# A change to a kernel

A Trainium2 kernel in raw Bass. Each change is traced through the code before it is run; then its result is given, and at the end why.

## The inputs

From the reference program:

~~~python
kernel_name = 'mk_seq_postln_d1_jaxref_r8_65ff3b'
~~~

The reference program's inputs, by name, type and shape:

~~~text
L0_attn_hidden_states: float32 [2, 1024, 128]
L0_attn_Wq: float32 [128, 128]
L0_attn_bq: float32 [128]
L0_attn_Wk: float32 [128, 128]
L0_attn_bk: float32 [128]
L0_attn_Wv: float32 [128, 128]
L0_attn_bv: float32 [128]
L0_ffn_ln1_g: float32 [128]
L0_ffn_ln1_b: float32 [128]
L0_ffn_ln2_g: float32 [128]
L0_ffn_ln2_b: float32 [128]
L0_ffn_wq: float32 [128, 128]
L0_ffn_bq: float32 [128]
L0_ffn_wk: float32 [128, 128]
L0_ffn_bk: float32 [128]
L0_ffn_wv: float32 [128, 128]
L0_ffn_bv: float32 [128]
L0_ffn_wo: float32 [128, 128]
L0_ffn_bo: float32 [128]
L0_ffn_gate_w: float32 [128, 8]
L0_ffn_gate_b: float32 [8]
L0_ffn_w1: float32 [8, 128, 512]
L0_ffn_b1: float32 [8, 512]
L0_ffn_w2: float32 [8, 512, 128]
L0_ffn_b2: float32 [8, 128]
~~~

## The kernel

This version passes the check below. Parts that the changes do not touch are left out, as marked.

~~~python
from contextlib import ExitStack
import numpy as np
import concourse.bass as bass
from concourse import mybir
ALU = mybir.AluOpType
ACT = mybir.ActivationFunctionType
AX_X = mybir.AxisListType.X
F32 = mybir.dt.float32
I32 = mybir.dt.int32
BF16 = mybir.dt.bfloat16
P = 128
B, SEQ, HS = 2, 1024, 128
H, D = 16, 8
BLK = 64
TT = SEQ // P
G = B * TT
E, F = 8, 512
FC = F // P
PAIRS = H // 2
UNITS = B * PAIRS
SLOTS = G + E
UB = 4
ROW = HS + 1
ROUND = 4
MOE_ORDER = [("w1", 0), ("w1", 1), ("w1", 2), ("w2", 0), ("w1", 3), ("w2", 1), ("w2", 2), ("w2", 3)]
W2_AT, B2_AT, B1_AT = F, F + FC * HS, F + FC * HS + HS
WEXP = B1_AT + FC
SLOT = 64
MROW = 6 * D
SCALE = float(np.float32(1.0 / np.sqrt(D)))
EPS = 1e-5
ROOT_STEPS = 3
HI, MID, LO = (0, 0), (3, 1), (5, 2)
AGAIN = ((0, 1, 0), (0, 2, 0), (0, 4, 3), (1, 3, 0), (1, 5, 0), (1, 4, 1))
def block_col(i):
    return BLK * {0: 0, SEQ // BLK - 1: 1, 1: SEQ // BLK - 1}.get(i, i)
def mm(bank, rows, col, left, right):
    return dict(bank=bank, rows=rows, col=col, left=left, right=right)
ALL, LOW, UPP = (0, P), (0, BLK), (BLK, P)
class Layer:
    pass
def full_layer():
    L = Layer()
    L.slots = 4 * TT
# ... lines 45 to 63 left out
def block_layer():
    L = Layer()
    L.slots = 13
# ... lines 67 to 88 left out
    def single(j, col):
        return [mm(0, LOW, col, (block_col(2 * j + 2), BLK), (j * P + BLK, BLK)),
                mm(0, UPP, col, (block_col(2 * j - 1), BLK), (j * P, BLK))]
    def single_v(h, e, j, col):
        q0, q1 = j * P, j * P + BLK
        return [(h, q0 // 512, e, (col, BLK), "upp", block_col(2 * j - 1) // P, q0 % 512),
                (h, q1 // 512, e, (col, BLK), "low", block_col(2 * j + 2) // P, q1 % 512)]
# ... lines 96 to 154 left out
def mark_ends(L):
    flat = [(g, i, m[:2]) for g, gr in enumerate(L.av_groups) for i, m in enumerate(gr["mms"])]
    first, last = {}, {}
    for g, i, key in flat:
        first.setdefault(key, (g, i))
        last[key] = (g, i)
    for g, gr in enumerate(L.av_groups):
        gr["mms"] = [m + (first[m[:2]] == (g, i), last[m[:2]] == (g, i)) for i, m in enumerate(gr["mms"])]
    return L
def unit_acts(L, li):
    S, acts = L.slots, []
    for u in range(UNITS):
        acts += [(u * S + e, 0, "EXP", u, e) for e in range(len(L.exp_tiles))]
        t0 = (u - 1) * S - L.lead
        acts += [(t0 + s, 1, "MAX", u, m) for m, s in enumerate(L.max_slot)]
        acts += [(u * S + s, 2, "AV", u, g) for g, s in enumerate(L.av_slot)]
        acts += [(u * S + L.av_slot[-1], 3, "OE", u, 0)]
        acts += [(t0 + S + L.at["MT"], 4, "MT", u, 0), ((u + 1) * S + L.at["OT"], 5, "OT", u, 0)]
        acts += [((u - 1) * S + L.at["V"], 8, "V", u, 0)]
        acts += [(t0 - L.at["K"], 6, "K", u, 0), (t0 - L.at["Q"], 7, "Q", u, 0)]
    return [(t, p, kind, li, u, k) for t, p, kind, u, k in acts]
QKV_STEPS = [("XT", 0, 0), ("XT", 1, 2)] + [("PJ", t, 3 + t) for t in range(TT)] + \
    [("PART", (0, 0), 8), ("PART", (0, 1), 9), ("PART", (1, 0), 11), ("PART", (0, 2), 12), ("LO", (0, 0), 14),
     ("LO", (0, 1), 15), ("PART", (1, 1), 13), ("PART", (1, 2), 16), ("LO", (1, 0), 18), ("LO", (1, 1), 19)]
NORM_STEPS = [("RES", 0, 0)] + [("SUM", (0, i), 2 + i) for i in range(TT // 2)] + [("ROOT", 0, 5)] + \
    [("SCALE", (0, i), 8 + i) for i in range(TT // 2)] + [("SUM", (1, i), 10 + i) for i in range(TT // 2)] + \
    [("ROOT", 1, 14)] + [("SCALE", (1, i), 16 + i) for i in range(TT // 2)] + [("AFFINE", 0, 18), ("AFFINE", 1, 19)]
POST_STEPS = [("CT", 0, 0), ("CT", 1, 2), ("WO", 0, 4), ("WO", 1, 6)] + \
    [("SUM", (0, i), 8 + i) for i in range(TT // 2)] + [("ROOT", 0, 12)] + \
    [("SCALE", (0, i), 14 + i) for i in range(TT // 2)] + [("AFFINE", 0, 16), ("AFFINE", 1, 18), ("NT", 0, 20),
                                                           ("NT", 1, 22), ("GATE", 0, 24)]
def between(steps, li, b, t0, pace):
    return [(t0 + pace * t, 9, kind, li, b, k) for kind, k, t in steps]
def plan(layers):
    A, F = layers
    RA, RF = 4, 3
    t_f = UNITS * A.slots * RA + 40
    acts = [(RA * a[0],) + a[1:] for a in unit_acts(A, 0)]
    acts += [(t_f + RF * a[0],) + a[1:] for a in unit_acts(F, 1)]
    acts += between(QKV_STEPS, 0, 1, -12 * RA, 6)
    half = PAIRS * A.slots * RA
    acts += between(NORM_STEPS, 1, 0, half + 20 * RA, 4)
    acts += between(QKV_STEPS, 1, 0, half + 40 * RA, 5)
    acts += between(NORM_STEPS, 1, 1, t_f + 12 * RF, 10)
    acts += between(QKV_STEPS, 1, 1, t_f + 80 * RF, 9)
    acts += between(POST_STEPS, 2, 0, t_f + (UNITS - 1) * F.slots * RF - 16 * RF, 5)
    acts += between(POST_STEPS, 2, 1, t_f + (UNITS + 2) * F.slots * RF, 1)
    acts.sort()
    for kind in ("K", "Q", "MAX", "MT", "EXP", "AV", "OE", "OT", "V"):
        mine = [a[3:] for a in acts if a[2] == kind]
        assert mine == sorted(mine)
    shared, before = {}, None
    for _, _, kind, li, u, k in acts:
        if kind in ("K", "Q", "MT", "OT", "XT", "PJ", "CT", "WO", "NT", "GATE"):
            shared[kind, li, u, k] = before
            before = (kind, li, u, k)
    parts, start, rounds = [], -10 ** 9, 2
    for L, r, t0 in ((A, RA, 0), (F, RF, t_f)):
        lo, span = t0 + r * L.cut, r * UB * L.slots
        parts.append((start, lo, 0))
        body = [a for a in acts if lo <= a[0] < lo + span]
        for i in range(1, rounds):
            again = [(t + i * span, p, kind, li, u + i * UB, x) for t, p, kind, li, u, x in body]
            assert again == [a for a in acts if lo + i * span <= a[0] < lo + (i + 1) * span]
            first = [a[2:] for a in body if a[2:] in shared][0]
            assert shared[first][0] == shared[again[[a[2:] for a in body].index(first)][2:]][0]
        parts.append((lo, lo + span, rounds))
        start = lo + rounds * span
    parts.append((start, 10 ** 9, 0))
    return [([a[2:] for a in acts if lo <= a[0] < hi], rounds) for lo, hi, rounds in parts], shared
def build(nc, x, Wq, bq, Wk, bk, Wv, bv, ln1_g, ln1_b, ln2_g, ln2_b, fwq, fbq, fwk, fbk, fwv, fbv, fwo, fbo,
          gate_w, gate_b, w1, b1, w2, b2, out):
    LAYERS = [mark_ends(block_layer()), mark_ends(full_layer())]
    PARTS, SHARED = plan(LAYERS)
    with ExitStack() as ctx:
        def sb(name, shape, dt=F32):
            return ctx.enter_context(nc.sbuf_tensor(name, shape, dt))
        def pb(name, shape, dt=F32):
            return ctx.enter_context(nc.psum_tensor(name, shape, dt))
        def sem(name):
            return ctx.enter_context(nc.semaphore(name))
        X = sb("X", [P, G, HS])
        X1 = sb("X1", [P, G, HS])
        CTX = sb("CTX", [P, TT, B, H * D])
        XT = sb("XT", [P, G * P])
        QKV = sb("QKV", [P, G, 2 * HS])
        VST = sb("VST", [P, TT, B, H * D])
        QK = sb("QK", [P, 2, TT, B, H, SLOT], BF16)
        WQKV = sb("WQKV", [P, 3 * HS])
        WF = sb("WF", [P, 3 * HS])
        BIAS = sb("BIAS", [P, 2, 3 * HS])
        WO = sb("WO", [P, HS])
        GW = sb("GW", [P, E])
        ROWS = sb("ROWS", [P, 5, HS])
        GB = sb("GB", [P, E])
        B1R = sb("B1R", [E * FC, P])
        IDF = sb("IDF", [P, P])
        IDB = sb("IDB", [P, P], BF16)
        QT = [sb(f"QT{i}", [P, SEQ], BF16) for i in range(UB)]
        KT = [sb(f"KT{i}", [P, 2, SEQ], BF16) for i in range(UB)]
        VB = [sb(f"VB{i}", [P, 3, TT, 2, 32]) for i in range(2)]
        PR = sb("PR", [P, 13, 512])
        NM = [sb(f"NM{i}", [P, 2 * TT]) for i in range(2)]
        NR = [sb(f"NR{i}", [P, 2 * TT]) for i in range(2)]
        MS = [sb(f"MS{i}", [P, 2, 3, TT], BF16) for i in range(2)]
        MT = [sb(f"MT{i}", [6 * TT, P], BF16) for i in range(2)]
        OS = sb("OS", [P, 512])
        WRAW = OS[:, 0:3 * HS].rearrange("p (i c) -> p i c", i=3)
        RS = sb("RS", [P, 2 * TT])
        ST = sb("ST", [P, G, 6])
        MV = sb("MV", [P, G, 2])
        VE = sb("VE", [P, G])
        SD = sb("SD", [P, G])
        RD = sb("RD", [P, G])
        NR2 = sb("NR2", [P, G])
        LG = sb("LG", [P, G, E])
        LE = sb("LE", [P, G, E])
        LM = sb("LM", [P, G])
        OH = sb("OH", [P, G, E])
        RANK = sb("RANK", [P, E])
        PREF = sb("PREF", [P, G, E])
        CUM = [sb(f"CUM{i}", [P, G, E]) for i in range(2)]
        TOT = sb("TOT", [P, G, E])
        TL = sb("TL", [P, E])
        EN = [sb(f"EN{i}", [P, E]) for i in range(2)]
        S128 = sb("S128", [P, E])
        POSF = sb("POSF", [P, G])
        POS = sb("POS", [P, G], mybir.dt.uint32)
        EJF = sb("EJF", [P, SLOTS])
        EJ = sb("EJ", [P, SLOTS], mybir.dt.int32)
        CMP = sb("CMP", [P, SLOTS, E])
        JC = sb("JC", [P, SLOTS])
        KC = sb("KC", [P, G])
        TRI = sb("TRI", [P, P])
        ONES = sb("ONES", [P, P])
        free = QK[:].rearrange("p w t b h s -> p (w t b h s)").bitcast(F32)
        WA = free[:, 0:E * WEXP].rearrange("p (e w) -> p e w", e=E)
        o = E * WEXP
        XSB = free[:, o:o + SLOTS * ROW].rearrange("p (s n) -> p s n", n=ROW)
        o += SLOTS * ROW
        WC = [free[:, o + i * WEXP:o + (i + 1) * WEXP] for i in range(3)] + \
            [PR[:, 0:3, :].rearrange("p a b -> p (a b)")[:, 0:WEXP]]
        o += 3 * WEXP
        YT = [free[:, o + i * HS:o + (i + 1) * HS] for i in range(ROUND)]
        HT = [PR[:, i, :] for i in (3, 4, 5, 12)]
        XST = PR[:, 6:6 + SLOTS // 4, :].rearrange("p a b -> p (a b)")
        IDS = sb("IDS", [P, SLOTS], mybir.dt.uint32)
        SPARE = sb("SPARE", [P, ROUND])
        ID1 = [sb(f"ID1{i}", [P, 1], mybir.dt.uint32) for i in range(ROUND)]
        MOE = CTX[:].rearrange("p t b c -> p (t b) c")
        ZERO = PR[:].rearrange("p a b -> p (a b)")[:, 0:8 * ROW]
        XS = nc.dram_tensor("sorted_rows", (SLOTS * P, ROW), F32).ap()
        YS = nc.dram_tensor("results", (ROUND * P + G * P, HS), F32).ap()
        HN2 = QKV[:].rearrange("p g c -> p (g c)")[:, 0:G * ROW].rearrange("p (g c) -> p g c", g=G)
        PM = [pb(f"PM{i}", [P, 1024]) for i in range(2)]
        PE = [pb(f"PE{i}", [P, 512]) for i in range(2)]
        PO = pb("PO", [P, 512])
        PX = pb("PX", [P, 512])
        PXB = PX[:].bitcast(BF16)
        YB = [PE[0][:, 0:HS], PE[1][:, 0:HS], PM[0][:, 0:HS], PM[0][:, 512:512 + HS]]
        TB = [PX, PO, PM[1][:, 512:1024], PM[1][:, 0:512]]
        PMR = [PM[i // 2][:, 512 * (i % 2):512 * (i % 2) + 512] for i in range(4)]
        s_x = [sem(f"s_x{b}") for b in range(B)]; s_w = sem("s_w"); s_b = sem("s_b"); s_ktz = sem("s_ktz"); s_small = sem("s_small"); s_out = sem("s_out")
        s_ident = sem("s_ident"); s_init = sem("s_init"); s_const = sem("s_const"); s_rank = sem("s_rank")
        s_wt = sem("s_wt"); s_wready = sem("s_wready"); s_bscaled = sem("s_bscaled")
        s_src = sem("s_src")
        s_xt = sem("s_xt"); s_xte = sem("s_xte")
        s_proj = sem("s_proj"); s_proje = sem("s_proje")
        s_part = sem("s_part"); s_rem = [sem(f"s_rem{b}") for b in range(B)]
        s_parts = [sem(f"s_parts{b}") for b in range(B)]
        s_trans = sem("s_trans"); s_qk = sem("s_qk"); s_k1 = sem("s_k1")
        s_maxmm = sem("s_maxmm"); s_max = sem("s_max"); s_split = sem("s_split")
        s_mt = sem("s_mt"); s_mte = sem("s_mte"); s_mrow = sem("s_mrow")
        s_sc = sem("s_sc"); s_exp = sem("s_exp"); s_v = sem("s_v")
        s_av = sem("s_av"); s_oe = sem("s_oe"); s_ot = sem("s_ot"); s_rs = sem("s_rs"); s_ctx = sem("s_ctx")
        s_dve = sem("s_dve")
        s_var = sem("s_var"); s_std = sem("s_std"); s_stat = sem("s_stat"); s_norm = sem("s_norm")
        s_res = sem("s_res"); s_newton = sem("s_newton"); s_ln = sem("s_ln"); s_aff = sem("s_aff")
        s_wo = sem("s_wo"); s_woe = sem("s_woe"); s_lg = sem("s_lg"); s_gate = sem("s_gate"); s_oh = sem("s_oh")
        s_count = sem("s_count"); s_pos = sem("s_pos"); s_zero = sem("s_zero"); s_zeroed = sem("s_zeroed")
        s_tri = sem("s_tri"); s_jc = sem("s_jc"); s_we = sem("s_we"); s_scat = sem("s_scat"); s_xs = [sem(f"s_xs{i}") for i in range(SLOTS // 8)]
        s_wc = sem("s_wc"); s_h = sem("s_h"); s_hte = sem("s_hte"); s_ids = sem("s_ids")
        s_y = sem("s_y"); s_ye = sem("s_ye"); s_id = sem("s_id")
        s_back = [sem(f"s_back{i}") for i in range(ROUND)]; s_moe = [sem(f"s_moe{b}") for b in range(B)]
        s_fin = sem("s_fin")
        NCONST = 3 * TT + E
        NX = [len(L.exp_tiles) for L in LAYERS]
        NMX = [len(L.max_steps) for L in LAYERS]
        NAV = [len(L.av_groups) for L in LAYERS]
        BX = [0, UNITS * NX[0]]
        BM = [0, UNITS * NMX[0]]
        BA = [0, UNITS * NAV[0]]
        BU = [0, UNITS]
        def wait(eng, s, value):
            if not (isinstance(value, int) and value <= 0):
                eng.wait_ge(s, value)
        def run(eng, do):
            for acts, rounds in PARTS:
                if not rounds:
                    for kind, li, u, k in acts:
                        do(kind, li, u, u, k)
                else:
                    with eng.Fori(0, rounds) as r:
                        for kind, li, u, k in acts:
                            do(kind, li, u, r * UB + u, k)
        def part(w, t0, b, place):
            return QK[:, w, t0:t0 + 4, b, :, place * D:(place + 1) * D]
        def rest(q, w):
            return QKV[:, 4 * q:4 * q + 4, w * HS:(w + 1) * HS].rearrange("p t (h d) -> p t h d", d=D)
        PART_ORDER = {0: [(0, 0), (1, 0), (0, 2), (1, 2)]}
        for b_ in (1, 2, 3):
            PART_ORDER[b_] = [k for kind, k, _ in QKV_STEPS if kind == "PART" and k[1] in (0, 2)]
        def part_count(li, b, k):
            return 2 * (4 * (2 * li + b) + PART_ORDER[2 * li + b].index(k) + 1)
        def root_steps(eng, ops, s, before, v, y, t):
            for i in range(ROOT_STEPS):
                for j, ins in enumerate((lambda: ops.tensor_tensor(t, y, y, ALU.mult),
                                         lambda: ops.tensor_tensor(t, t, v, ALU.mult),
                                         lambda: ops.tensor_scalar(t, t, -0.5, 1.5, ALU.mult, ALU.add),
                                         lambda: ops.tensor_tensor(y, y, t, ALU.mult))):
                    ins().then_inc(s, 1)
                    eng.wait_ge(s, before + 4 * i + j + 1)
        def exp_bank(li, u0, u, k):
            if li == 1 and isinstance(u, int) and u == UNITS - 1:
                return ([PE[0][:], PE[1][:]] + PMR)[k % 6]
            return PE[(u0 * NX[li] + k) % 2][:]
        def post_count(kind, u, k):
            return 8 + 4 * u + (2 if kind == "NT" else 0) + k + 1
        def kt_free(eng, li, u):
            if isinstance(u, int) and u < UB:
                wait(eng, s_sc, BX[li] + (u - UB + 1) * NX[0])
            else:
                eng.wait_ge(s_sc, BX[li] + (u - UB + 1) * NX[li])
        block = ctx.enter_context(nc.Block())
        @block.sync
        def _(sp):
            for i, w in enumerate((Wq, Wk, Wv)):
                sp.dma_start(WRAW[:, i, :], w[:, :]).then_inc(s_w, 16)
            def load_x(b):
                xb = x[b]
                g = b * TT
                sp.dma_start(X[:, g + 1:g + 7, :], xb[P:7 * P, :].rearrange("(j p) c -> p j c", p=P)).then_inc(s_x[b], 16)
                for t, half, blk in ((0, 0, 0), (0, 1, 15), (7, 0, 14), (7, 1, 1)):
                    sp.dma_start(X[half * BLK:(half + 1) * BLK, g + t, :],
                                 xb[blk * BLK:(blk + 1) * BLK, :]).then_inc(s_x[b], 16)
            load_x(0)
            for i, v in enumerate((bq, bk, bv, fbq, fbk, fbv)):
                sp.dma_start(BIAS[:, i // 3, (i % 3) * HS:(i % 3 + 1) * HS], v.partition_broadcast(P)).then_inc(s_b, 16)
            load_x(1)
            for i, w in enumerate((fwq, fwk, fwv)):
                sp.dma_start(WF[:, i * HS:(i + 1) * HS], w[:, :]).then_inc(s_small, 16)
            sp.dma_start(WO[:], fwo[:, :]).then_inc(s_small, 16)
            sp.dma_start(GW[:], gate_w[:, :]).then_inc(s_small, 16)
            sp.dma_start(GB[:], gate_b.partition_broadcast(P)).then_inc(s_small, 16)
            for i, v in enumerate((ln1_g, ln1_b, ln2_g, ln2_b, fbo)):
                sp.dma_start(ROWS[:, i, :], v.partition_broadcast(P)).then_inc(s_small, 16)
            sp.dma_start(B1R[:], b1.rearrange("e (c f) -> (e c) f", f=P)).then_inc(s_small, 16)
            sp.wait_ge(s_zero, 1)
            for i in range(SLOTS // 8):
                sp.dma_start(XS[i * 8 * P:(i + 1) * 8 * P, :].rearrange("(s p) n -> p s n", p=P),
                             ZERO.rearrange("p (s n) -> p s n", n=ROW)).then_inc(s_zeroed, 16)
            def do(kind, li, u0, u, k):
                if kind == "MT":
                    sp.wait_ge(s_mte, BU[li] + u + 1)
                    for h in range(2):
                        row = h * SLOT + MROW
                        sp.dma_start(QT[u0 % UB][row:row + 3, :].rearrange("s (t q) -> s t q", t=TT),
                                     MT[u0 % 2][h * 3 * TT:(h + 1) * 3 * TT, :]).then_inc(s_mrow, 16)
            run(sp, do)
            sp.wait_ge(s_trans, 4 * UNITS)
            sp.dma_start(WA[:, :, 0:F], w1.rearrange("e h f -> h e f")).then_inc(s_we, 16)
            for c in range(FC):
                sp.dma_start(WA[:, :, W2_AT + c * HS:W2_AT + (c + 1) * HS],
                             w2[:, c * P:(c + 1) * P, :].rearrange("e f n -> f e n")).then_inc(s_we, 16)
            sp.dma_start(WA[:, :, B2_AT:B1_AT], b2.rearrange("e n -> (e n)").partition_broadcast(P)
                         .rearrange("p (e n) -> p e n", n=HS)).then_inc(s_we, 16)
            sp.wait_ge(s_scat, 16 * G)
            for i in range(SLOTS // 8):
                sp.dma_start(XSB[:, 8 * i:8 * i + 8, :],
                             XS[i * 8 * P:(i + 1) * 8 * P, :].rearrange("(s p) n -> p s n", p=P)).then_inc(s_xs[i], 16)
            for i in range(ROUND):
                sp.wait_ge(s_back[i], 16 * (SLOTS // ROUND + 1))
            for b in range(B):
                sp.dma_start(MOE[:, b * TT:(b + 1) * TT, :],
                             YS[ROUND * P + b * SEQ:ROUND * P + (b + 1) * SEQ, :].rearrange("(t p) n -> p t n", p=P)).then_inc(s_moe[b], 16)
            for b in range(B):
                g = b * TT
                sp.wait_ge(s_fin, (b + 1) * TT)
                ob = out[b]
                sp.dma_start(ob[P:7 * P, :].rearrange("(j p) c -> p j c", p=P), X1[:, g + 1:g + 7, :]).then_inc(s_out, 16)
                for t, half, blk in ((0, 0, 0), (0, 1, 15), (7, 0, 14), (7, 1, 1)):
                    sp.dma_start(ob[blk * BLK:(blk + 1) * BLK, :],
                                 X1[half * BLK:(half + 1) * BLK, g + t, :]).then_inc(s_out, 16)
            sp.wait_ge(s_out, 16 * 5 * B)
        @block.gpsimd
        def _(pool):
            nc.gpsimd.memset(IDF[:], 0.0).then_inc(s_rank, 1)
# ... lines 452 to 456 left out
            for i in range(UB):
                nc.gpsimd.memset(KT[i][:], 0.0).then_inc(s_ktz, 1)
            nc.gpsimd.memset(ONES[:], 1.0).then_inc(s_tri, 1)
            nc.gpsimd.memset(TRI[:], 1.0).then_inc(s_tri, 1)
            pool.wait_ge(s_tri, 2)
            nc.gpsimd.affine_select(out=TRI[:], in_=TRI[:], compare_op=ALU.is_gt, fill=0.0, base=0,
                                    pattern=[[1, P]], channel_multiplier=-1).then_inc(s_tri, 1)
            for j in range(SLOTS):
                nc.gpsimd.memset(JC[:, j:j + 1], float(j)).then_inc(s_jc, 1)
            pool.wait_ge(s_jc, SLOTS)
            nc.gpsimd.tensor_scalar(KC[:], JC[:, 0:G], float(P), None, ALU.mult).then_inc(s_jc, 1)
            pool.wait_ge(s_ident, 2)
            n = 0
# ... lines 470 to 477 left out
            def do(kind, li, u0, u, k):
                L = LAYERS[li] if li < 2 else None
                if kind == "RES":
                    pool.wait_ge(s_x[u], 16 * 5)
                    pool.wait_ge(s_ctx, 2 * PAIRS * (u + 1))
                    xb = X[:, u * TT:(u + 1) * TT, :]
                    nc.gpsimd.tensor_tensor(xb, xb, CTX[:, :, u, :], ALU.add).then_inc(s_res, 1)
                if kind == "ROOT" and (li, u) != (2, 1):
                    n = 2 * u + k if li == 1 else 4 + u
                    pool.wait_ge(s_var, n + 1)
                    root_steps(pool, nc.gpsimd, s_newton, 4 * ROOT_STEPS * n, VE[:, 0:TT], RD[:, 0:TT], SD[:, 0:TT])
                if kind == "AFFINE" and (li, u) != (2, 1):
                    n, row = (2 * u + 1, 0) if li == 1 else (4 + u, 2)
                    if li == 1 and u == 0:
                        pool.wait_ge(s_small, 16 * 12)
                    pool.wait_ge(s_norm, TT * n + 4 * k + 4)
                    xb = (X[:] if li == 1 else HN2[:, :, 0:HS])[:, u * TT + 4 * k:u * TT + 4 * k + 4, :]
                    nc.gpsimd.tensor_tensor(xb, xb, ROWS[:, row:row + 1, :].broadcast_to([P, 4, HS]),
                                            ALU.mult).then_inc(s_aff, 1)
                    pool.wait_ge(s_aff, 4 * (li - 1) + 2 * u + k + 1)
                    nc.gpsimd.tensor_tensor(xb, xb, ROWS[:, row + 1:row + 2, :].broadcast_to([P, 4, HS]),
                                            ALU.add).then_inc(s_src, 1)
                if kind == "PART" and k[1] == 1:
                    q = 2 * u + k[0]
                    pool.wait_ge(s_proje, 2 * (G * li + 4 * q + 4))
                    pool.wait_ge(s_part, part_count(li, u, (k[0], 0)))
                    for w in range(2):
                        nc.gpsimd.tensor_tensor(rest(q, w), rest(q, w), part(w, 4 * k[0], u, HI[w]),
                                                ALU.subtract).then_inc(s_rem[u], 1)
                if kind == "V":
                    pool.wait_ge(s_proje, 2 * (G * li + (G if u0 >= L.late["V"] else TT)))
# ... lines 509 to 547 left out
            with pool.Fori(0, SLOTS // ROUND) as r:
                for i in range(ROUND):
# ... lines 550 to 556 left out
                    pool.indirect_dma_start(out=YS, out_offset=bass.IndirectOffsetOnAxis(ap=ID1[i][:], axis=0),
                                            in_=YT[i], in_offset=None).then_inc(s_back[i], 16)
        @block.scalar
        def _(act):
            act.wait_ge(s_wt, 3)
            nc.scalar.mul(WQKV[:, 0:HS], PX[:, 0:HS], SCALE).then_inc(s_wready, 1)
            nc.scalar.copy(WQKV[:, HS:3 * HS], PX[:, HS:3 * HS]).then_inc(s_wready, 1)
            act.wait_ge(s_b, 16 * 6)
            for i in range(2):
                nc.scalar.mul(BIAS[:, i, 0:HS], BIAS[:, i, 0:HS], SCALE).then_inc(s_bscaled, 1)
            def parts(li, b, half, k):
                q, t0 = 2 * b + half, 4 * half
                if k == 0:
                    act.wait_ge(s_proje, 2 * (G * li + 4 * q + 4))
                else:
                    act.wait_ge(s_rem[b], 4 * li + 2 * half + 2)
                for w in range(2):
                    nc.scalar.copy(part(w, t0, b, (HI, MID)[k // 2][w]), rest(q, w)).then_inc(s_part, 1)
            def transposed(n, q):
                act.wait_ge(s_xt, n + 1)
                nc.scalar.copy(XT[:, q * 512:(q + 1) * 512], (PE[n] if n < 2 else PX)[:]).then_inc(s_xte, 1)
            for q in range(2):
                transposed(q, q)
            for k in (0, 2):
                for q in range(2):
                    parts(0, 0, q, k)
            act.wait_ge(s_small, 16 * 12)
            nc.scalar.mul(WF[:, 0:HS], WF[:, 0:HS], SCALE).then_inc(s_wready, 1)
            def do(kind, li, u0, u, k):
                L = LAYERS[li] if li < 2 else None
# ... lines 587 to 590 left out
                if kind == "K":
                    if li == 0 and isinstance(u, int) and u == 0:
                        act.wait_ge(s_ktz, UB)
                    kt_free(act, li, u)
                    act.wait_ge(s_trans, 2 * BU[li] + 2 * u + 1)
                    nc.scalar.copy(KT[u0 % UB][0:SLOT, 0, :], PXB[0:SLOT, :]).then_inc(s_qk, 1)
                if kind == "PART" and k[1] in (0, 2):
                    parts(li, u, *k)
                if kind == "Q":
                    act.wait_ge(s_trans, 2 * BU[li] + 2 * u + 2)
                    nc.scalar.copy(QT[u0 % UB][:], PXB).then_inc(s_qk, 1)
                if kind == "EXP":
                    n = L.exp_tiles[k]["n"]
                    count = BX[li] + u * NX[li] + k
                    act.wait_ge(s_sc, count + 1)
                    e = k - L.ring
                    du = 0
# ... lines 608 to 611 left out
                    if li == 1 and isinstance(u, int) and u + du < 0:
                        act.wait_ge(s_av, BA[1] - NAV[0] + [i for i, gr in enumerate(LAYERS[0].av_groups)
                                                            if gr["last"] >= k][0] + 1)
                    elif not isinstance(u, int) or u + du >= 0:
                        act.wait_ge(s_av, BA[li] + (u + du) * NAV[li] + g + 1)
                    nc.scalar.activation(PR[:, k % L.ring, 0:n], exp_bank(li, u0, u, k)[:, 0:n],
                                         ACT.Exp).then_inc(s_exp, 1)
            act.wait_ge(s_zeroed, 16 * (SLOTS // 8))
            run(act, do)
            act.wait_ge(s_wt, 4)
            nc.scalar.copy(WA[:, :, B1_AT:WEXP], PM[0][:, 0:E * FC].rearrange("p (e c) -> p e c", e=E)).then_inc(s_wready, 1)
            for q in range(SLOTS // 4):
                act.wait_ge(s_xt, 16 + q + 1)
                nc.scalar.copy(XST[:, q * 512:(q + 1) * 512], PE[q % 2][:]).then_inc(s_xte, 1)
            act.wait_ge(s_pos, 3)
            act.wait_ge(s_wready, 4)
            act.wait_ge(s_we, 16 * (2 + FC))
            with act.Fori(0, SLOTS // ROUND) as r:
                for i in range(ROUND):
                    n = r * ROUND + i
                    e = act.value_load(EJ[0:1, bass.ds(n, 1)], min_val=0, max_val=E - 1)
                    act.wait_ge(s_ye, n + 1)
                    act.nop(nofuse=True)
                    nc.scalar.copy(WC[i].unsqueeze(1), WA[:, bass.ds(e, 1), :]).then_inc(s_wc, 1)
        @block.vector
        def _(dve):
            chain = [0]
            def link(ins):
                chain[0] += 1
                ins.then_inc(s_dve, 1)
                dve.wait_ge(s_dve, chain[0])
            def step(ins):
                chain[0] += 1
                ins.then_inc(s_dve, 1)
            nc.vector.memset(ZERO, 0.0).then_inc(s_zero, 1)
            for w in range(2):
# ... lines 648 to 655 left out
            def projected(li, g, ps):
                bias = BIAS[:, li, :]
                b, t = divmod(g, TT)
                dve.wait_ge(s_proj, G * li + g + 1)
                if g % TT == 0 and li == 1:
                    dve.wait_ge(s_v, 3 * PAIRS * (b + 1))
                nc.vector.tensor_tensor(QKV[:, g, :], ps[:, 0:2 * HS], bias[:, 0:2 * HS], ALU.add).then_inc(s_proje, 1)
                nc.vector.tensor_tensor(VST[:, t, b, :], ps[:, 2 * HS:3 * HS], bias[:, 2 * HS:3 * HS],
                                        ALU.add).then_inc(s_proje, 1)
            def last_parts(li, b, half, w):
                q, t0 = 2 * b + half, 4 * half
                dve.wait_ge(s_rem[b], 4 * li + 2 * half + 2)
                dve.wait_ge(s_part, part_count(li, b, (half, 2)))
                nc.vector.tensor_tensor(part(w, t0, b, LO[w]), rest(q, w), part(w, t0, b, MID[w]),
                                        ALU.subtract).then_inc(s_parts[b], 1)
                for to, of in [a[1:] for a in AGAIN if a[0] == w]:
                    nc.vector.tensor_copy(part(w, t0, b, to), part(w, t0, b, of)).then_inc(s_parts[b], 1)
            def root_guess(v, y, t):
                link(nc.vector.tensor_scalar(t.bitcast(I32), v.bitcast(I32), 1, None, ALU.logical_shift_right))
                return nc.vector.tensor_scalar(y.bitcast(I32), t.bitcast(I32), -1.0, float(0x5f3759df), ALU.mult, ALU.add)
            def norm(src, dst, g0, g1, fin=None):
                for g in range(g0, g1):
                    step(nc.vector.bn_stats(ST[:, g, :], src[:, g, :]))
                dve.wait_ge(s_dve, chain[0])
                for g in range(g0, g1):
                    step(nc.vector.bn_aggr(MV[:, g, :], ST[:, g, :]))
                dve.wait_ge(s_dve, chain[0])
                link(nc.vector.tensor_scalar(VE[:, g0:g1], MV[:, g0:g1, 1], EPS, None, ALU.add))
                link(root_guess(VE[:, g0:g1], RD[:, g0:g1], SD[:, g0:g1]))
                root_steps(dve, nc.vector, s_dve, chain[0], VE[:, g0:g1], RD[:, g0:g1], SD[:, g0:g1])
                chain[0] += 4 * ROOT_STEPS
                for g in range(g0, g1):
                    ins = nc.vector.tensor_scalar(dst[:, g, :], src[:, g, :], MV[:, g, 0:1], RD[:, g:g + 1],
                                                  ALU.subtract, ALU.mult)
                    if fin is None:
                        step(ins)
                    else:
                        ins.then_inc(fin, 1)
                if fin is None:
                    dve.wait_ge(s_dve, chain[0])
            dve.wait_ge(s_bscaled, 2)
            for g in range(TT):
                projected(0, g, PMR[g % 4])
            for q in range(2):
                dve.wait_ge(s_proje, 2 * (4 * q + 4))
                dve.wait_ge(s_part, part_count(0, 0, (q, 0)))
                for w in range(2):
                    nc.vector.tensor_tensor(rest(q, w), rest(q, w), part(w, 4 * q, 0, HI[w]),
                                            ALU.subtract).then_inc(s_rem[0], 1)
            for q in range(2):
                for w in range(2):
                    last_parts(0, 0, q, w)
            def do(kind, li, u0, u, k):
                L = LAYERS[li] if li < 2 else None
                if kind == "SUM":
                    src, n = (X, X1)[k[0]], 2 * u + k[0]
                    if li == 1 and k[0] == 0:
                        dve.wait_ge(s_res, u + 1)
                    if li == 2:
                        n = 4 + u
                        dve.wait_ge(s_woe, 4 * (u + 1))
                    wait(dve, s_norm, TT * n if k[0] == 0 else TT * n - TT + 2 * k[1] + 2)
                    tiles = (2 * k[1], 2 * k[1] + 1)
                    for t in tiles:
                        step(nc.vector.bn_stats(ST[:, t, :], src[:, u * TT + t, :]))
                    dve.wait_ge(s_dve, chain[0])
                    for t in tiles:
                        step(nc.vector.bn_aggr(MV[:, t, :], ST[:, t, :]))
                    if tiles[1] == TT - 1:
                        dve.wait_ge(s_dve, chain[0])
                        link(nc.vector.tensor_scalar(VE[:, 0:TT], MV[:, 0:TT, 1], EPS, None, ALU.add))
                        root_guess(VE[:, 0:TT], RD[:, 0:TT], SD[:, 0:TT]).then_inc(s_var, 1)
                if kind == "SCALE":
                    n, src, dst = 2 * u + k[0], (X, X1)[k[0]], (X1, X)[k[0]]
                    if li == 2:
                        n, dst = 4 + u, HN2[:, :, 0:HS]
                    if (li, u) != (2, 1):
                        dve.wait_ge(s_newton, 4 * ROOT_STEPS * (n + 1))
                    elif k[1] == 0:
                        dve.wait_ge(s_var, n + 1)
                        root_steps(dve, nc.vector, s_dve, chain[0], VE[:, 0:TT], RD[:, 0:TT], SD[:, 0:TT])
                        chain[0] += 4 * ROOT_STEPS
                    for t in (2 * k[1], 2 * k[1] + 1):
                        g = u * TT + t
                        nc.vector.tensor_scalar(dst[:, g, :], src[:, g, :], MV[:, t, 0:1], RD[:, t:t + 1],
                                                ALU.subtract, ALU.mult).then_inc(s_norm, 1)
                if kind == "AFFINE" and (li, u) == (2, 1):
                    dve.wait_ge(s_norm, TT * (4 + u) + 4 * k + 4)
                    xb = HN2[:, TT + 4 * k:TT + 4 * k + 4, 0:HS]
                    link(nc.vector.tensor_tensor(xb, xb, ROWS[:, 2:3, :].broadcast_to([P, 4, HS]), ALU.mult))
                    nc.vector.tensor_tensor(xb, xb, ROWS[:, 3:4, :].broadcast_to([P, 4, HS]), ALU.add).then_inc(s_src, 1)
                if kind == "WO":
                    g0, n = u * TT + 4 * k, 2 * (2 * u + k)
                    dve.wait_ge(s_wo, 2 * u + k + 1)
                    nc.vector.tensor_tensor(X[:, g0:g0 + 4, :], PX[:].rearrange("p (t c) -> p t c", t=4),
                                            X1[:, g0:g0 + 4, :], ALU.add).then_inc(s_woe, 1)
                    dve.wait_ge(s_woe, n + 1)
                    nc.vector.tensor_tensor(X[:, g0:g0 + 4, :], X[:, g0:g0 + 4, :],
                                            ROWS[:, 4:5, :].broadcast_to([P, 4, HS]), ALU.add).then_inc(s_woe, 1)
                if kind == "GATE":
                    dve.wait_ge(s_gate, u + 1)
                    nc.vector.tensor_tensor(LG[:, u * TT:(u + 1) * TT, :],
                                            PX[:, 0:TT * E].rearrange("p (g e) -> p g e", e=E),
                                            GB[:].unsqueeze(1).broadcast_to([P, TT, E]), ALU.add).then_inc(s_lg, 1)
                if kind == "PJ":
                    projected(li, u * TT + k, PX)
# ... lines 762 to 791 left out
                if kind == "OT":
# ... lines 793 to 798 left out
                    for h in range(2):
                        o = CTX[:].rearrange("p t b c -> p t (b c)")[:, :, bass.ds((u * 2 + h) * D, D)] \
                            .rearrange("p (a c) d -> p c a d", a=2)
                        nc.vector.tensor_tensor(o, px[:, :, h, :, 0:D],
                                                rs[:, :, h, :].unsqueeze(3).broadcast_to([P, 4, 2, D]),
                                                ALU.mult).then_inc(s_ctx, 1)
            run(dve, do)
            dve.wait_ge(s_lg, 2)
# ... lines 807 to 814 left out
            dve.wait_ge(s_count, 3)
            dve.wait_ge(s_jc, SLOTS + 1)
            step(nc.vector.tensor_copy(PREF[:], PO[:, 0:G * E].rearrange("p (g e) -> p g e", e=E)))
            step(nc.vector.tensor_copy(TOT[:], PX[:, 0:G * E].rearrange("p (g e) -> p g e", e=E)))
            link(nc.vector.tensor_copy(CUM[0][:], PX[:, 0:G * E].rearrange("p (g e) -> p g e", e=E)))
            link(nc.vector.tensor_tensor(POSF[:], KC[:], PX[:, 2 * P:2 * P + 1].broadcast_to([P, G]), ALU.add))
            step(nc.vector.tensor_copy(SPARE[:], POSF[:, 0:ROUND]))
            nc.vector.tensor_scalar(HN2[:, :, HS], POSF[:], float(ROUND * P), None, ALU.add).then_inc(s_pos, 1)
            dve.wait_ge(s_pos, 1)
            a, b_ = CUM
            for d in (1, 2, 4, 8):
# ... lines 826 to 843 left out
            link(nc.vector.tensor_tensor(PREF[:], PREF[:], OH[:], ALU.mult))
            link(nc.vector.tensor_reduce(POSF[:], PREF[:], AX_X, ALU.add))
            nc.vector.tensor_copy(POS[:], POSF[:]).then_inc(s_pos, 1)
            link(nc.vector.tensor_tensor(CMP[:], c[:].unsqueeze(1).broadcast_to([P, SLOTS, E]),
                                         JC[:].unsqueeze(2).broadcast_to([P, SLOTS, E]), ALU.is_le))
            link(nc.vector.tensor_reduce(EJF[:], CMP[:], AX_X, ALU.add))
            nc.vector.tensor_scalar(EJ[:], EJF[:], float(E - 1), None, ALU.min).then_inc(s_pos, 1)
            dve.wait_ge(s_pos, 3)
            link(nc.vector.tensor_tensor(X[:], X[:], X1[:], ALU.add))
            for i in range(SLOTS // 8):
                dve.wait_ge(s_xs[i], 16)
            nc.vector.tensor_tensor(IDS[:].rearrange("p (r i) -> p r i", i=ROUND),
                                    XSB[:, :, HS].rearrange("p (r i) -> p r i", i=ROUND),
                                    SPARE[:].unsqueeze(1).broadcast_to([P, SLOTS // ROUND, ROUND]),
                                    ALU.max).then_inc(s_ids, 1)
            dve.nop(nofuse=True).then_inc(s_hte, ROUND * FC)
            dve.nop(nofuse=True).then_inc(s_ye, ROUND)
            with dve.Fori(0, SLOTS // ROUND) as r:
                for step_, i in MOE_ORDER:
                    n = r * ROUND + i
                    if step_ == "w1":
                        dve.wait_ge(s_h, n + ROUND + 1)
                        dve.wait_ge(s_y, n + 1)
                        for f in range(FC):
                            nc.vector.tensor_scalar(HT[i][:, f * P:(f + 1) * P], TB[i][:, f * P:(f + 1) * P],
                                                    WC[i][:, B1_AT + f:B1_AT + f + 1], 0.0,
                                                    ALU.add, ALU.max).then_inc(s_hte, 1)
                    else:
                        dve.wait_ge(s_y, n + ROUND + 1)
                        dve.wait_ge(s_back[i], r * 16 + 16)
                        nc.vector.tensor_tensor(YT[i], YB[i], WC[i][:, B2_AT:B1_AT], ALU.add).then_inc(s_ye, 1)
            for b in range(B):
                g0, g1 = b * TT, (b + 1) * TT
                dve.wait_ge(s_moe[b], 16)
                link(nc.vector.tensor_tensor(X[:, g0:g1, :], X[:, g0:g1, :], MOE[:, g0:g1, :], ALU.add))
                norm(X, X1, g0, g1, s_fin)
        @block.tensor
        def _(pe):
            pe.wait_ge(s_ident, 2)
            pe.wait_ge(s_w, 16 * 3)
            for i in range(3):
                pe.transpose(PX[:, i * P:(i + 1) * P], WRAW[:, i, :], IDF[:]).then_inc(s_wt, 1)
            def tile_transposes(q, src, bank):
                for t in range(4):
                    ins = pe.transpose(bank[:, t * P:(t + 1) * P], src(4 * (q % 4) + t), IDF[:])
                ins.then_inc(s_xt, 1)
            def projection(li, g, bank):
                pe.wait_ge(s_xte, 4 * li + g // 4 + 1)
                pe.matmul(bank[:, 0:3 * HS], XT[:, g * P:(g + 1) * P], (WQKV, WF)[li][:], start=True,
                          stop=True).then_inc(s_proj, 1)
            pe.wait_ge(s_x[0], 16 * 5)
            for q in range(2):
                tile_transposes(q, lambda g: X[:, g, :], PE[q])
# ... lines 897 to 901 left out
            def shared_free(kind, li, u0, u, k):
# ... lines 903 to 905 left out
                if k2 == "XT":
                    pe.wait_ge(s_xte, 4 * l2 + 2 * u2 + x2 + 1)
                    return
                if k2 in ("CT", "NT"):
                    pe.wait_ge(s_xte, post_count(k2, u2, x2))
                    return
                if k2 == "WO":
# ... lines 913 to 926 left out
            def do(kind, li, u0, u, k):
                L = LAYERS[li] if li < 2 else None
                q, kt, vb = QT[u0 % UB], KT[u0 % UB], VB[u0 % 2]
                if kind == "XT":
                    if li == 0:
                        pe.wait_ge(s_x[1], 16 * 5)
                    else:
                        pe.wait_ge(s_src, 2 * u + k + 1)
                    shared_free(kind, li, u0, u, k)
                    tile_transposes(4 * li + 2 * u + k, lambda g: X[:, g, :], PX)
                if kind == "PJ":
                    if li == 1:
                        pe.wait_ge(s_wready, 3)
                        pe.wait_ge(s_small, 16 * 12)
                    shared_free(kind, li, u0, u, k)
                    projection(li, u * TT + k, PX)
# ... lines 943 to 1073 left out
_INS = ['hidden_states', 'Wq', 'bq', 'Wk', 'bk', 'Wv', 'bv']
_FFN = ['ln1_g', 'ln1_b', 'ln2_g', 'ln2_b', 'wq', 'bq', 'wk', 'bk', 'wv', 'bv', 'wo', 'bo', 'gate_w', 'gate_b',
        'w1', 'b1', 'w2', 'b2']
_NAMES = ['L0_attn_' + n for n in _INS] + ['L0_ffn_' + n for n in _FFN]
def kernel(**inputs):
# ... lines 1079 to 1084 left out
    for name in _NAMES:
        a = _np.ascontiguousarray(inputs[name])
        arrays[f"in_{name}_dram"] = a
        args.append(nc.dram_tensor(f"in_{name}_dram", a.shape, _mybir.dt.from_np(a.dtype), kind="ExternalInput").ap())
    args.append(nc.dram_tensor("out_0_dram", (B, SEQ, HS), F32, kind="ExternalOutput").ap())
# ... lines 1090 to 1093 left out
~~~

## The check

Each version is built for the chip and then run in the instruction-level simulator with its race detector on. The run must end, and the outputs must be finite and agree with the reference within bounds. A version can fail by a data race, a semaphore race, a deadlock, NaN or inf, wrong values, a read of memory that it has not written, or a refusal by the build. The simulator fills memory that was never written with NaN and refuses most reads of bytes that still belong to an earlier tile.

## Change 1, to the kernel above

~~~diff
--- before.py
+++ after.py
@@ -18,6 +18,7 @@
 FC = F // P
 PAIRS = H // 2
 UNITS = B * PAIRS
+DVE_SHARE = 5
 SLOTS = G + E
 UB = 4
 ROW = HS + 1
@@ -266,7 +267,7 @@
         VE = sb("VE", [P, G])
         SD = sb("SD", [P, G])
         RD = sb("RD", [P, G])
-        NR2 = sb("NR2", [P, G])
+        NMR = sb("NMR", [P, G])
         LG = sb("LG", [P, G, E])
         LE = sb("LE", [P, G, E])
         LM = sb("LM", [P, G])
@@ -328,15 +329,15 @@
         s_sc = sem("s_sc"); s_exp = sem("s_exp"); s_v = sem("s_v")
         s_av = sem("s_av"); s_oe = sem("s_oe"); s_ot = sem("s_ot"); s_rs = sem("s_rs"); s_ctx = sem("s_ctx")
         s_dve = sem("s_dve")
-        s_var = sem("s_var"); s_std = sem("s_std"); s_stat = sem("s_stat"); s_norm = sem("s_norm")
-        s_res = sem("s_res"); s_newton = sem("s_newton"); s_ln = sem("s_ln"); s_aff = sem("s_aff")
+        s_var = sem("s_var"); s_stat = sem("s_stat"); s_norm = sem("s_norm")
+        s_res = sem("s_res"); s_newton = sem("s_newton"); s_aff = sem("s_aff")
         s_wo = sem("s_wo"); s_woe = sem("s_woe"); s_lg = sem("s_lg"); s_gate = sem("s_gate"); s_oh = sem("s_oh")
         s_count = sem("s_count"); s_pos = sem("s_pos"); s_zero = sem("s_zero"); s_zeroed = sem("s_zeroed")
         s_tri = sem("s_tri"); s_jc = sem("s_jc"); s_we = sem("s_we"); s_scat = sem("s_scat"); s_xs = [sem(f"s_xs{i}") for i in range(SLOTS // 8)]
         s_wc = sem("s_wc"); s_h = sem("s_h"); s_hte = sem("s_hte"); s_ids = sem("s_ids")
         s_y = sem("s_y"); s_ye = sem("s_ye"); s_id = sem("s_id")
         s_back = [sem(f"s_back{i}") for i in range(ROUND)]; s_moe = [sem(f"s_moe{b}") for b in range(B)]
-        s_fin = sem("s_fin")
+        s_fin = sem("s_fin"); s_fin1 = sem("s_fin1")
         NCONST = 3 * TT + E
         NX = [len(L.exp_tiles) for L in LAYERS]
         NMX = [len(L.max_steps) for L in LAYERS]
@@ -439,7 +440,9 @@
                              YS[ROUND * P + b * SEQ:ROUND * P + (b + 1) * SEQ, :].rearrange("(t p) n -> p t n", p=P)).then_inc(s_moe[b], 16)
             for b in range(B):
                 g = b * TT
-                sp.wait_ge(s_fin, (b + 1) * TT)
+                sp.wait_ge(s_fin, (b + 1) * TT - (DVE_SHARE if b == B - 1 else 0))
+                if b == B - 1:
+                    sp.wait_ge(s_fin1, DVE_SHARE)
                 ob = out[b]
                 sp.dma_start(ob[P:7 * P, :].rearrange("(j p) c -> p j c", p=P), X1[:, g + 1:g + 7, :]).then_inc(s_out, 16)
                 for t, half, blk in ((0, 0, 0), (0, 1, 15), (7, 0, 14), (7, 1, 1)):
@@ -620,10 +623,6 @@
             run(act, do)
             act.wait_ge(s_wt, 4)
             nc.scalar.copy(WA[:, :, B1_AT:WEXP], PM[0][:, 0:E * FC].rearrange("p (e c) -> p e c", e=E)).then_inc(s_wready, 1)
-            for q in range(SLOTS // 4):
-                act.wait_ge(s_xt, 16 + q + 1)
-                nc.scalar.copy(XST[:, q * 512:(q + 1) * 512], PE[q % 2][:]).then_inc(s_xte, 1)
-            act.wait_ge(s_pos, 3)
             act.wait_ge(s_wready, 4)
             act.wait_ge(s_we, 16 * (2 + FC))
             with act.Fori(0, SLOTS // ROUND) as r:
@@ -633,6 +632,11 @@
                     act.wait_ge(s_ye, n + 1)
                     act.nop(nofuse=True)
                     nc.scalar.copy(WC[i].unsqueeze(1), WA[:, bass.ds(e, 1), :]).then_inc(s_wc, 1)
+            for b in range(B):
+                act.wait_ge(s_stat, b + 1)
+                for g in range(b * TT, (b + 1) * TT - (DVE_SHARE if b == B - 1 else 0)):
+                    nc.scalar.activation(X1[:, g, :], X[:, g, :], ACT.Identity, bias=NMR[:, g:g + 1],
+                                         scale=RD[:, g:g + 1]).then_inc(s_fin, 1)
         @block.vector
         def _(dve):
             chain = [0]
@@ -673,26 +677,6 @@
             def root_guess(v, y, t):
                 link(nc.vector.tensor_scalar(t.bitcast(I32), v.bitcast(I32), 1, None, ALU.logical_shift_right))
                 return nc.vector.tensor_scalar(y.bitcast(I32), t.bitcast(I32), -1.0, float(0x5f3759df), ALU.mult, ALU.add)
-            def norm(src, dst, g0, g1, fin=None):
-                for g in range(g0, g1):
-                    step(nc.vector.bn_stats(ST[:, g, :], src[:, g, :]))
-                dve.wait_ge(s_dve, chain[0])
-                for g in range(g0, g1):
-                    step(nc.vector.bn_aggr(MV[:, g, :], ST[:, g, :]))
-                dve.wait_ge(s_dve, chain[0])
-                link(nc.vector.tensor_scalar(VE[:, g0:g1], MV[:, g0:g1, 1], EPS, None, ALU.add))
-                link(root_guess(VE[:, g0:g1], RD[:, g0:g1], SD[:, g0:g1]))
-                root_steps(dve, nc.vector, s_dve, chain[0], VE[:, g0:g1], RD[:, g0:g1], SD[:, g0:g1])
-                chain[0] += 4 * ROOT_STEPS
-                for g in range(g0, g1):
-                    ins = nc.vector.tensor_scalar(dst[:, g, :], src[:, g, :], MV[:, g, 0:1], RD[:, g:g + 1],
-                                                  ALU.subtract, ALU.mult)
-                    if fin is None:
-                        step(ins)
-                    else:
-                        ins.then_inc(fin, 1)
-                if fin is None:
-                    dve.wait_ge(s_dve, chain[0])
             dve.wait_ge(s_bscaled, 2)
             for g in range(TT):
                 projected(0, g, PMR[g % 4])
@@ -850,6 +834,9 @@
             nc.vector.tensor_scalar(EJ[:], EJF[:], float(E - 1), None, ALU.min).then_inc(s_pos, 1)
             dve.wait_ge(s_pos, 3)
             link(nc.vector.tensor_tensor(X[:], X[:], X1[:], ALU.add))
+            for q in range(SLOTS // 4):
+                dve.wait_ge(s_xt, 16 + q + 1)
+                nc.vector.tensor_copy(XST[:, q * 512:(q + 1) * 512], PE[q % 2][:]).then_inc(s_xte, 1)
             for i in range(SLOTS // 8):
                 dve.wait_ge(s_xs[i], 16)
             nc.vector.tensor_tensor(IDS[:].rearrange("p (r i) -> p r i", i=ROUND),
@@ -876,7 +863,22 @@
                 g0, g1 = b * TT, (b + 1) * TT
                 dve.wait_ge(s_moe[b], 16)
                 link(nc.vector.tensor_tensor(X[:, g0:g1, :], X[:, g0:g1, :], MOE[:, g0:g1, :], ALU.add))
-                norm(X, X1, g0, g1, s_fin)
+                for g in range(g0, g1):
+                    step(nc.vector.bn_stats(ST[:, g, :], X[:, g, :]))
+                dve.wait_ge(s_dve, chain[0])
+                for g in range(g0, g1):
+                    step(nc.vector.bn_aggr(MV[:, g, :], ST[:, g, :]))
+                dve.wait_ge(s_dve, chain[0])
+                link(nc.vector.tensor_scalar(VE[:, g0:g1], MV[:, g0:g1, 1], EPS, None, ALU.add))
+                link(root_guess(VE[:, g0:g1], RD[:, g0:g1], SD[:, g0:g1]))
+                root_steps(dve, nc.vector, s_dve, chain[0], VE[:, g0:g1], RD[:, g0:g1], SD[:, g0:g1])
+                chain[0] += 4 * ROOT_STEPS
+                link(nc.vector.tensor_tensor(NMR[:, g0:g1], MV[:, g0:g1, 0], RD[:, g0:g1], ALU.mult))
+                nc.vector.tensor_scalar(NMR[:, g0:g1], NMR[:, g0:g1], -1.0, None, ALU.mult).then_inc(s_stat, 1)
+                if b == B - 1:
+                    for g in range(g1 - DVE_SHARE, g1):
+                        nc.vector.tensor_scalar(X1[:, g, :], X[:, g, :], MV[:, g, 0:1], RD[:, g:g + 1],
+                                                ALU.subtract, ALU.mult).then_inc(s_fin1, 1)
         @block.tensor
         def _(pe):
             pe.wait_ge(s_ident, 2)
~~~

### Trace

1. The hunks, in order.
- `DVE_SHARE = 5` is new.
- `NR2` becomes `NMR`, with the same shape [128, 16] F32.
- `s_std` and `s_ln` are dropped. `s_fin1` is added, and `s_stat` stays.
- SP: the last batch waits for `s_fin` at 16-5 and for `s_fin1` at 5.
- ACT: the six `XST` copies (PE[0]/PE[1] to PR rows 6 to 11, `s_xt`, `s_xte`) are removed, and so is `act.wait_ge(s_pos, 3)`.
- ACT: after the expert loop, Identity activations write `X1` from `X`, `NMR` and `RD`, after waits on `s_stat`.
- DVE: `norm` is removed.
- DVE: the six `XST` copies are added after `X[:] + X1[:]` and before the `s_xs` waits.
- DVE tail: the statistics are written inline, `NMR` is computed, `s_stat` is raised, and five tiles are normalized on DVE.

2. Output counts. For b=0, SP waits for `s_fin` >= 8. For b=1 it waits for 16-5 = 11 and for `s_fin1` >= 5. ACT runs g=0..7 for b=0, which is 8 increments, then g=8..10 for b=1, which is 3, for a total of 11. DVE runs g=11..15, which is 5 on `s_fin1`. Each semaphore has one incrementing engine here. All 16 tiles are written exactly once. The counts agree.

3. The final arithmetic. ACT computes RD*x + NMR with NMR = -(mean*RD), which equals (x-mean)*RD. `NMR` is first written through `link(...)`, which waits for completion. The in-place multiply by -1.0 then carries `.then_inc(s_stat, 1)`. Both [P,1] operands are in SBUF, which ACTIVATE may take as bias and scale pointers, by the Trainium skill's page "ScalarE: Activation LUTs". `act.wait_ge(s_stat, b + 1)` asks for 1 and then 2. `RD` and `X` were finished through `s_dve` waits before `NMR` was formed, so the increment covers them too. The five DVE tiles read MV and RD, which were also waited for.

4. Does the DVE work of b=1 touch what ACT still reads for b=0? The b=1 writes go to X[:, 8:16], ST, MV, VE, RD and SD columns 8:16, NMR[:, 8:16] and X1[:, 11:16]. ACT for b=0 reads columns 0:8. These are disjoint. The write of `X1` by ACT comes after the DVE read of X1 in `link(... X[:], X[:], X1[:] ...)`, which completes long before `s_stat`. This is closed.

5. Moving the XST copies: can DVE block itself? SLOTS = 24, so q runs 0..5 with waits for `s_xt` at 17 to 22. The PE transposes need XSB, which SP loads after `s_scat` >= 256. The scatter needs POS and the HN2 rows, and both have already been produced (`s_pos` reaches 3 before the copies). PE reuses PE[0] for q=2 after an `s_xte` count, which DVE now supplies in the same order. The PE lines are left out, but nothing printed makes DVE owe PE anything later than these copies. No cycle is visible.

6. Legality and memory of the copies. DVE reads fp32 PSUM, 512 columns in one bank, and writes fp32 SBUF, which is allowed. The destination PR rows 6..11 held exp tiles. Those were read by PE in AV groups before the transposes, and matmuls complete in program order on TensorE, so `s_xt` >= 17 covers those reads. The consumers of XST wait on `s_xte`, which is raised by whichever engine writes it. The DVE increments start after `s_xt` 17, after the earlier phases of that count.

7. ACT writes of `WC[3]`, which lies in PR rows 0..2, formerly came after the `s_xt` waits. Now `act.wait_ge(s_ye, n + 1)` precedes each copy. The first increment comes from `dve.nop(nofuse=True).then_inc(s_ye, ROUND)`. The DVE sequencer reaches that nop only after its waits for `s_xt` 22 and for `s_xs`. The nop gives no completion of DVE copies, but WC does not overlap XST. The old PR readers are finished by `s_xt`. This is closed.

8. The removed `act.wait_ge(s_pos, 3)`. Its purpose is found from the writer: `nc.vector.tensor_scalar(EJ[:], EJF[:], float(E - 1), None, ALU.min).then_inc(s_pos, 1)` is the third increment. The reader on ACT is `e = act.value_load(EJ[0:1, bass.ds(n, 1)], min_val=0, max_val=E - 1)`. Does any remaining wait order the two? ACT order on the first trip, r=0, i=0, n=0:
- `act.wait_ge(s_wt, 4)`: raised by a PE transpose of B1R into PM[0].
- `act.wait_ge(s_wready, 4)`: the fourth increment is ACT's own copy into WA, after two for WQKV and one for WF.
- `act.wait_ge(s_we, 16 * (2 + FC))`: 96, from the w1, four w2 and b2 DMAs, which SP issues after `s_trans` >= 4*UNITS and before it waits for `s_scat`.
- `value_load` of EJ[0,0].
- only then `act.wait_ge(s_ye, 1)`.

The `s_ye` wait, which would carry DVE's progress past `dve.wait_ge(s_pos, 3)`, stands behind the load.

9. Later trips: for n=1, the load follows the satisfied wait `s_ye` >= 1 of n=0, so DVE had passed `dve.wait_ge(s_pos, 3)`. The same holds for n=12 and n=23. Only the load for n=0 is exposed.

10. Could `s_we` or `s_wt` carry the order indirectly? The `s_we` DMAs depend on the QK transposes of all units, which precede the batch 1 post steps, the gate and the counts. They have no link to EJ. The PE line that raises the fourth `s_wt` is left out. To help, PE would have to observe `s_pos` >= 3 or a later DVE event before a transpose of B1R, which needs none of that. Even an order after XSB arrival would not obviously suffice, because the scatter needs POS (`s_pos` 2) while EJ is written after it. The printed lines show no edge.

11. Consequence. EJ is written once, by DVE, and the first ACT load can run before or during that write. An early load would take bytes never written and use them as an expert index. A late load would give the right value but stay unordered. The weights' DMAs (about 4 MiB) are issued near the last units, so either timing is plausible. The detector sees two accesses to EJ[0,0] with nothing between them.

12. Forecast. The tail counts, the final normalization and the moved XST copies hold. The fault met first is the unordered `value_load` of EJ at n=0, after the loss of `act.wait_ge(s_pos, 3)`. It is a data race on SBUF between DVE and ACT. The next possibility is a never-written read of the same cell. The remaining doubt is the left-out PE line that raises `s_wt` to 4.

Verdict before the run: it fails with a data race (chance of passing: 12 in 100).

### Result

The version read memory that it had not written, or went out of bounds.

~~~text
RuntimeError: Attempt to read data for sbuf tensor EJ (id: 66) accessed memory that's uninitialized
~~~

## Trying a fix

Step 8 found this fault: the unwritten `EJ` of the message is what the first `value_load` reads at n=0, ahead of `s_ye`, once `act.wait_ge(s_pos, 3)` is gone. That wait must return to ACT, on any line before the loop; one wait covers every trip.

~~~diff
--- before.py
+++ after.py
@@ -626,4 +626,5 @@
             act.wait_ge(s_wready, 4)
             act.wait_ge(s_we, 16 * (2 + FC))
+            act.wait_ge(s_pos, 3)
             with act.Fori(0, SLOTS // ROUND) as r:
                 for i in range(ROUND):
~~~

The third `s_pos` increment rides on the write of `EJ`, so every load now follows it. DVE raises it before the moved `XST` copies and owes ACT nothing later than the exponentials and the weight copies that ACT has already issued, so no cycle is visible. The output counts of 11 and 5 are untouched. What remains is a second fault hidden by the first, in the left-out PE lines around `s_xte` or `s_wt`; that weighs little. Chance of passing: 90 in 100.

The patched version passed the check.

The run confirms that `act.wait_ge(s_pos, 3)` ahead of the first load is enough; the patched version was not run on a chip. It is a cure: the load needs this edge, and the rest of the change stays. The try's "on any line before the loop" is too wide: before `run(act, do)` the wait would block ACT, whose exponentials DVE needs before it writes `EJ`. The try's "owes ACT nothing" has the direction reversed: a cycle would need DVE to wait, before it writes `EJ`, for something that ACT does after the new wait, and the printed lines show no such need. The moved `XST` copies were not tested alone.

## Why change 1 failed

The deciding rule comes from the overview page of the Trainium skill: engines run in parallel and are ordered only by semaphores. Before the change, ACT's own wait for the third increment of `s_pos` held back the first load. A chip could be harmed too (not run): if the load came early there, stale bytes would serve as the expert index for slot 0.

The trace in hindsight. Steps 8 to 10 found the right load, the right writer and the missing edge. The wrong part is the ranking in step 12. Step 11 left the order open with "either timing is plausible", and step 12 then put the data race first and the never-written read second, without comparing the two paths. The last sentence of step 11 did not come true in this run either: the run stopped at the load, before the write.

The printed code leans towards the early load. The weight DMAs follow SP's last `MT` step and `sp.wait_ge(s_trans, 4 * UNITS)`, that is 64, and the plan places both before the post steps of batch 1. On DVE, `EJ` comes after `run(dve, do)`, the counts, the `CUM` passes, the `POS` write and the `CMP` reduction, most of them chained by `link`. `EJ` has no earlier writer, so a load that wins this race meets memory never written.

Step 11's "about 4 MiB" leaves out `b2`: `w1` and `w2` are 2 MiB each, and the `b2` broadcast writes another 0.5 MiB into SBUF. That does not alter the finding.

To carry over. When copies and waits move from one engine to another, check for each deleted wait which later read or write on the old engine relied on it, here a `value_load` that stands before the loop's first `s_ye` wait. If the unordered writer is the buffer's only one and ends a longer chain than the reader's, weigh a never-written read above a reported race.
